# Three-layer transformer decoder with cross-attention and top-two expert routing

A Trainium2 kernel in raw Bass, and a series of changes to it. Each change is traced through the code, then its result is given.

The kernel runs 16 pairs of batch items through three layers as a software pipeline: in step `i`, layer `l` works on item pair `i - l`, so `active(i)` lists the layers at work. The tensor, scalar, vector and pool engines walk the list `PHASES` once per step, while the sync engine loads `X` and `CTX` and stores the result. The projection and expert products split their float32 operands into high and low parts, and `three_pass` sums the partial products in PSUM. Four `WB` banks are handed out in the order of `USES`, and `claim` makes the tensor engine wait on the previous reader of a bank. Semaphores that count trips per layer, and ring counters such as `max_psum`, `probs_done` and `pv_psum`, order most of the rest.

## The inputs

The reference program's inputs, by name, type and shape:

~~~text
x: float32 [32, 128, 256]
ctx_1024: float32 [32, 128, 256]
mask_1x1xSxS2_ik0: int32 [1, 1, 128, 128]
L0_attn_W_qkv: float32 [256, 768]
L0_attn_b_qkv: float32 [768]
L0_attn_W_proj: float32 [256, 256]
L0_attn_b_proj: float32 [256]
L0_xattn_wq: float32 [256, 256]
L0_xattn_bq: float32 [256]
L0_xattn_wk: float32 [256, 256]
L0_xattn_bk: float32 [256]
L0_xattn_wv: float32 [256, 256]
L0_xattn_bv: float32 [256]
L0_xattn_wo: float32 [256, 256]
L0_xattn_bo: float32 [256]
L0_ffn_W_qkv: float32 [256, 768]
L0_ffn_b_qkv: float32 [768]
L0_ffn_W_gate: float32 [256, 8]
L0_ffn_b_gate: float32 [8]
L0_ffn_W_experts: float32 [8, 256, 256]
L0_ffn_b_experts: float32 [8, 256]
~~~

## The kernel

This version passes the check below. Parts that the changes do not touch are left out, as marked.

~~~python
from contextlib import ExitStack
import concourse.bass as bass
from concourse import mybir
from concourse.alu_op_type import AluOpType as ALU
ACT = mybir.ActivationFunctionType
F32 = mybir.dt.float32
F32R = mybir.dt.float32r
BF16 = mybir.dt.bfloat16
U32 = mybir.dt.uint32
AX = mybir.AxisListType
P = 128
D = 256
H = 16
DH = D // H
E = 8
B = 32
PB = 2
TOK = PB * P
NSTEP = B // PB
NL = 3
C = D // P
PAIRS = H // 2
QUAD = 32
SCALE = DH ** -0.5
EPS = 1e-5
MASKED = -(2.0 ** 100)
VG = D + E
WQ, WK, WV, WO = 0, D, 2 * D, 3 * D
WE = 2 * D + VG
WCOLS = [4 * D, 4 * D, WE + E * D]
RB_V = [0, 2 * D, 4 * D]
RB_O = [D, 3 * D]
RB_COLS = 4 * D + VG
HALF = [0, 0, 1]
PHASES = [
    ("xt", 0), ("xt", 2), ("proj", 0), ("xt", 1), ("proj", 2), ("max", 0), ("proj", 1),
    ("max", 2), ("maxt", 0), ("gate", 2), ("max", 1), ("maxt", 2), ("experts", 0), ("maxt", 1),
    ("attend", 2), ("experts", 1), ("z", 2), ("attend", 0), ("experts", 2), ("z", 0), ("attend", 1),
    ("zt", 0), ("out", 0), ("z", 1), ("experts", 3), ("zt", 1), ("out", 1), ("finish", 2),
]
PROJ_USES = [["q", "k", "v0"], ["ct", "q", "k", "v0"], ["q", "k", "v0", "v1"]]
WORK_BANKS = 4
def work_uses():
    uses = []
    for phase, l in PHASES:
        if phase == "xt":
            uses.append(("xt", l))
        if phase == "proj":
            uses += [(u, l) for u in PROJ_USES[l]]
        if phase == "maxt":
            uses.append(("maxt", l))
        if phase == "gate":
            uses.append(("gt", 2))
        if phase == "attend":
# ... lines 55 to 66 left out
USES = work_uses()
RING_LAYERS_MAX = [l for ph, l in PHASES if ph == "max"]
RING_LAYERS_ATT = [l for ph, l in PHASES if ph == "attend"]
def active(i):
    return [l for l in range(NL) if 0 <= i - l < NSTEP]
def decoder(nc, x, ctx, mask, w, rows, cols, eb, consts, out):
    with ExitStack() as stack:
        def sb(name, shape, dt=F32):
            return stack.enter_context(nc.sbuf_tensor(name, shape, dt))
        def sem(name):
            return stack.enter_context(nc.semaphore(name))
        def per_layer(name, layers=range(NL)):
            return {l: sem(f"{name}_{l}") for l in layers}
        def bufs(name, shape, dt=F32, n=NL):
            return [sb(f"{name}{l}", shape, dt) for l in range(n)]
        X = bufs("x", [P, PB, D])
        XB = bufs("res", [P, PB, D])
        CTX = sb("ctx", [P, PB, D])
        XH = bufs("x_hi", [P, C, TOK], F32R)
        XL = bufs("x_lo", [P, C, TOK], F32R)
        CH = sb("c_hi", [P, C, TOK], F32R)
        CL = sb("c_lo", [P, C, TOK], F32R)
        QF = sb("q_full", [P, C, TOK])
        KF = sb("k_full", [P, C, TOK])
        QH = bufs("q_hi", [P, C, TOK], F32R, 2)
        KH = bufs("k_hi", [P, C, TOK], F32R)
        KL = bufs("k_lo", [P, C, TOK], F32R)
        QBH = bufs("q_pair_hi", [P, C, 2, TOK], F32R)
        QBL = bufs("q_pair_lo", [P, C, 2, TOK], F32R)
        KBH = bufs("k_pair_hi", [P, C, 2, TOK], F32R, 2)
        VA = bufs("v_ones", [P, PB, H, QUAD])
        NM = sb("neg_max", [P, PB, H])
        NMB = sb("neg_max_parts", [P, PB, 4, 2, H], BF16)
        MT = bufs("neg_max_t", [P, TOK], BF16)
        PR = bufs("probs", [P, PB, 2, P], F32, 3)
        ZA = bufs("z_aug", [P, 4, P], F32, 2)
        Z = bufs("z", [P, PB, H, DH])
        RZ = sb("z_recip", [P, PB, PAIRS, 2])
        ST = sb("bn_stats", [P, NL, PB, 6])
        MV = sb("mean_var", [P, NL, PB, 2])
        VE = sb("var_eps", [P, NL, PB])
        RS = sb("rstd", [P, NL, PB])
        GL = sb("gate_logits", [P, PB, E])
        GN = sb("gate_neg_max", [P, PB])
        GE = sb("gate_exp", [P, PB, E])
        GS = sb("gate_sum", [P, PB])
        GR = sb("gate_recip", [P, PB])
        GP = sb("gate_probs", [P, PB, E])
        GT = sb("gate_top", [P, PB, 8])
        GI = sb("gate_index", [P, PB, 8], U32)
        GF = sb("gate_index_f", [P, PB, 8])
        G1 = sb("combine_first", [P, PB, E])
        G2 = sb("combine_second", [P, PB, E])
        CB = sb("combine", [P, PB, QUAD])
        CBT = sb("combine_t", [QUAD, TOK])
        WH = [sb(f"w_hi{l}", [P, C, WCOLS[l]], F32R) for l in range(NL)]
        WL = [sb(f"w_lo{l}", [P, C, WCOLS[l]], F32R) for l in range(NL)]
        IDF = sb("ident_f", [P, P])
        IDB = sb("ident_b", [P, P], BF16)
        CONST = sb("consts", [P, P + P + H + 2 + E])
        MI = sb("mask_int", [P, P], mybir.dt.int32)
        MF = sb("mask_f", [P, P])
        MQ = bufs("mask_qk", [P, P], BF16, 2)
        MK = bufs("mask_kq", [P, P], BF16, 2)
        SEL = sb("head_rows", [P, H, P], BF16)
        RB = sb("row_bias", [P, RB_COLS])
        COLB = sb("col_bias", [P, NL, 2, C])
        QBI = sb("q_bias_scaled", [P, NL, C])
        EB = sb("expert_bias", [E, D])
        NHALF = sb("minus_half", [P, PB])
        EPSC = sb("epsilon", [P, PB])
        SPARE = sb("spare", [P, 1])
        SM = [stack.enter_context(nc.psum_tensor(f"max_scores{i}", [P, PB, 2, P], F32)) for i in range(2)]
        SS = [stack.enter_context(nc.psum_tensor(f"scores{i}", [P, PB, 2, P], F32)) for i in range(2)]
        WB = [stack.enter_context(nc.psum_tensor(f"work{i}", [P, 512], F32)) for i in range(WORK_BANKS)]
        def bank(name, l):
            return WB[USES.index((name, l)) % WORK_BANKS]
        const_loaded = sem("const_loaded")
        stage_loaded = [sem(f"stage_loaded{n}") for n in range(3)]
        w_hi_done = sem("w_hi_done")
        w_lo_done = sem("w_lo_done")
# ... lines 148 to 207 left out
        for l in (0, 1):
            read_by[("zt", l)] = zl_done[l]
            read_by[("o", l)] = sum_done[l]
        read_by[("ct", 1)] = cl_done
        read_by[("v1", 2)] = v_done[(2, 1)]
        read_by[("gt", 2)] = gt_done
        read_by[("eb", 2)] = eb_done
        for g in range(4):
            for b in range(PB):
                read_by[(f"e{g}{b}", 2)] = e_done[g]
        def steps(eng, body):
            def straight(i):
                body(active(i), {c: i + c for c in range(-3, 2)}, i, ring_base(i))
            for i in range(NL):
                straight(i)
            with eng.Fori(NL, NSTEP) as i:
                at = {c: eng.snap(i + c) for c in range(-2, 2)}
                body(list(range(NL)), at, None, eng.snap((i - 1) * (NL * PAIRS)))
            for i in range(NSTEP, NSTEP + NL - 1):
                straight(i)
        def ring_base(i):
            return PAIRS * sum(len(active(j)) for j in range(i))
        def previous_use(name, l, layers, i):
            u = USES.index((name, l))
            mine = u % WORK_BANKS
            for v in range(u - 1, -1, -1):
                if v % WORK_BANKS == mine and USES[v][1] in layers:
                    return USES[v], 0
            before = layers if i is None else active(i - 1)
            for v in range(len(USES) - 1, -1, -1):
                if v % WORK_BANKS == mine and USES[v][1] in before:
                    return USES[v], 1
            return None, 0
        def claim(eng, name, l, layers, at, i):
            use, ago = previous_use(name, l, layers, i)
            if use is not None:
                eng.wait_ge(read_by[use], at[1 - use[1] - ago])
        x_v = x.rearrange("(n b) s d -> n s b d", b=PB)
        ctx_v = ctx.rearrange("(n b) s d -> n s b d", b=PB)
        out_v = out.rearrange("(n b) s d -> n s b d", b=PB)
        def cols_of(ap, a, b):
            return ap.rearrange("(c p) n -> p c n", p=P)[:, :, a:b]
# ... lines 250 to 257 left out
        for g in range(E // 2):
            pieces.append((2, WE + 2 * g * D, 2 * D,
                           [(j * D, cols_of(w["experts"][2 * g + j], 0, D)) for j in range(2)]))
        staged = [16 * sum(len(q[3]) for q in pieces[n % 3:n + 1:3]) for n in range(len(pieces))]
        def stage(n, ncols):
            return VA[n % 3][:, :, :, :].rearrange("p b h d -> p (b h d)")[:, 0:C * ncols].rearrange(
                "p (c n) -> p c n", c=C)
        block = stack.enter_context(nc.Block())
        @block.sync
        def _(sp):
            n_const = 0
            for dst, src in ((CONST[:, :], consts), (MI[:, :], mask), (RB[:, :], rows),
                             (COLB[:, :, :, :].rearrange("p l q c -> p (l q c)"), cols),
                             (EB[:, :], eb)):
                sp.dma_start(dst, src).then_inc(const_loaded, 16)
                n_const += 16
            sp.dma_start(X[0][:, :, :], x_v[0]).then_inc(x_loaded, 16)
            sp.dma_start(CTX[:, :, :], ctx_v[0]).then_inc(ctx_loaded, 16)
            for n, (l, c0, ncols, parts) in enumerate(pieces):
                if n >= 3:
                    sp.wait_ge(w_lo_done, n - 2)
                for off, src in parts:
                    sp.dma_start(stage(n, ncols)[:, :, off:off + src.shape[2]], src).then_inc(stage_loaded[n % 3], 16)
            def load_x(i, at1):
                sp.wait_ge(xt_psum[0], at1)
                sp.wait_ge(xb_done[0], at1)
                sp.dma_start(X[0][:, :, :], x_v[at1]).then_inc(x_loaded, 16)
            def load_ctx(i, at0):
                sp.wait_ge(ct_psum, at0)
                sp.dma_start(CTX[:, :, :], ctx_v[at0]).then_inc(ctx_loaded, 16)
            def store(n, at):
                sp.wait_ge(norm_done[2], at)
                sp.dma_start(out_v[n], XB[2][:, :, :]).then_inc(out_stored, 16)
            load_x(0, 1)
            load_x(1, 2)
            load_ctx(1, 1)
            with sp.Fori(2, NSTEP - 1) as i:
                one = sp.snap(i + 1)
                two = sp.snap(i - 1)
                load_x(i, one)
                load_ctx(i, sp.snap(i + 0))
                store(sp.snap(i - 2), two)
            load_ctx(NSTEP - 1, NSTEP - 1)
            for n in range(NSTEP - 3, NSTEP):
                store(n, n + 1)
            sp.wait_ge(out_stored, 16 * NSTEP)
            sp.wait_ge(const_loaded, n_const)
        CONSTS_LOADED = 16 * 5
        @block.tensor
        def _(pe):
            pe.wait_ge(setup_v, 1)
            for j in range(2):
                pe.transpose(WB[j][:, 0:P // 2].bitcast(BF16), MQ[j][:, :], IDB[:, :]).then_inc(setup_pe, 1)
            pe.wait_ge(setup_v, 3)
            pe.wait_ge(setup_p, 1)
            pe.wait_ge(w_lo_done, len(pieces))
            def three_pass(dst, lhs_h, lhs_l, rhs_h, rhs_l):
                for c in range(C):
                    mm = None
                    for k, (a, b) in enumerate(((lhs_h, rhs_h), (lhs_h, rhs_l), (lhs_l, rhs_h))):
                        mm = pe.matmul(dst, a(c), b(c), start=(c == 0 and k == 0), stop=(c == C - 1 and k == 2))
                return mm
            def transpose_tokens(src, dst):
                for b in range(PB):
                    for c in range(C):
                        mm = pe.transpose(dst[:, c * TOK + b * P:c * TOK + (b + 1) * P],
                                          src[:, b, c * P:(c + 1) * P], IDF[:, :])
                return mm
            def step(layers, at, i, base):
                def mine(name, l):
                    claim(pe, name, l, layers, at, i)
                    return bank(name, l)
                def ring(kind, l, p):
                    order = [m for m in (RING_LAYERS_MAX if kind == "max" else RING_LAYERS_ATT) if m in layers]
                    return PAIRS * order.index(l) + p
                def xt(l):
                    if l == 0:
                        pe.wait_ge(x_loaded, at[1] * 16)
                    else:
                        pe.wait_ge(norm_done[l - 1], at[1 - l])
                    dst = mine("xt", l)
                    transpose_tokens(X[l], dst).then_inc(xt_psum[l], 1)
                def proj(l):
                    new = at[1 - l]
                    pe.wait_ge(xl_done[l], new)
                    kh, kl = XH[l], XL[l]
                    if l == 1:
# ... lines 345 to 348 left out
                    for name, off, hi, lo, ps in (("q", WQ, XH[l], XL[l], q_psum[l]), ("k", WK, kh, kl, k_psum[l])):
                        if name == "k" and l == 1:
                            pe.wait_ge(cl_done, new)
                        dst = mine(name, l)
                        for t in range(C):
                            mm = three_pass(dst[:, t * TOK:(t + 1) * TOK],
                                            lambda c: WH[l][:, c, off + t * P:off + (t + 1) * P],
                                            lambda c: WL[l][:, c, off + t * P:off + (t + 1) * P],
                                            lambda c: hi[:, c, :], lambda c: lo[:, c, :])
                        mm.then_inc(ps, 1)
                    width = VG if l == 2 else D
                    dst = mine("v0", l)
                    for b in range(PB):
# ... lines 362 to 367 left out
                        if l == 2 or b == 1:
                            mm.then_inc(v_psum[(l, b if l == 2 else 0)], 1)
                def row_max(l):
                    pe.wait_ge(qh_done[l], at[1 - l])
                    pe.wait_ge(kb_done[l], at[1 - l])
                    for p in range(PAIRS):
# ... lines 374 to 383 left out
                        if l < 2:
                            mm = pe.matmul(dst[:, :, :, :], IDB[:, :],
                                           MQ[l][:, :].unsqueeze(1).to_broadcast([P, 2 * PB, P]),
                                           start=False, stop=True, skip_group_check=True)
                        mm.then_inc(max_psum, 1)
                def max_t(l):
                    pe.wait_ge(nm_done[l], at[1 - l])
                    dst = mine("maxt", l)
                    for b in range(PB):
                        mm = pe.transpose(dst[:, b * P // 2:(b + 1) * P // 2].bitcast(BF16),
                                          NMB[:, b, :, :, :].rearrange("p r k h -> p (r k h)"), IDB[:, :])
                    mm.then_inc(mt_psum[l], 1)
                def attend(l):
                    for s in (mt_done[l], qb_done[l]):
                        pe.wait_ge(s, at[1 - l])
                    for b in range(PB if l == 2 else 1):
                        pe.wait_ge(v_done[(l, b)], at[1 - l])
                    def scores(p):
# ... lines 402 to 416 left out
                        for h2 in range(2):
                            mm = pe.matmul(dst[:, :, h2, :], SEL[j:j + QUAD, 2 * p + h2, :],
                                           MT[l][j:j + QUAD, :].rearrange("p (b q) -> p b q", b=PB),
                                           start=False, stop=(h2 == 1), tile_position=(j, 0),
                                           skip_group_check=True)
                        mm.then_inc(score_psum, 1)
                    def values(p, dst):
                        g = ring("att", l, p)
                        pe.wait_ge(probs_done, base + (g + 1))
                        for b in range(PB):
                            for h2 in range(2):
                                j = QUAD * (2 * b + h2)
                                mm = pe.matmul(dst[j:j + QUAD, (p % 4) * P:(p % 4 + 1) * P],
                                               VA[l][:, b, 2 * p + h2, :], PR[g % 3][:, b, h2, :],
                                               start=True, stop=True, tile_position=(0, j))
                        mm.then_inc(pv_psum, 1)
                    dst = None
                    for p in range(PAIRS + 1):
# ... lines 435 to 440 left out
                def z_tokens(l):
                    for f in range(2):
                        pe.wait_ge(za_done[(l, f)], at[1 - l])
                        dst = mine(f"z{f}", l)
                        for p in range(4):
                            mm = pe.transpose(dst[:, p * P:(p + 1) * P], ZA[f][:, p, :], IDF[:, :])
                        mm.then_inc(z_psum[(l, f)], 1)
                def z_transposed(l):
                    for f in range(2):
                        pe.wait_ge(z_done[(l, f)], at[1 - l])
                    dst = mine("zt", l)
                    for b in range(PB):
                        for c in range(C):
                            mm = pe.transpose(dst[:, c * TOK + b * P:c * TOK + (b + 1) * P],
                                              Z[l][:, b, :, :].rearrange("p h d -> p (h d)")[:, c * P:(c + 1) * P],
                                              IDF[:, :])
                    mm.then_inc(zt_psum[l], 1)
                def out_proj(l):
                    pe.wait_ge(zl_done[l], at[1 - l])
                    dst = mine("o", l)
                    for b in range(PB):
                        mm = three_pass(dst[:, b * D:(b + 1) * D],
                                        lambda c: XH[l][:, c, b * P:(b + 1) * P],
                                        lambda c: XL[l][:, c, b * P:(b + 1) * P],
                                        lambda c: WH[l][:, c, WO:WO + D], lambda c: WL[l][:, c, WO:WO + D])
                    mm.then_inc(o_psum[l], 1)
                def gate_t():
                    pe.wait_ge(gate[8], at[-1])
                    dst = mine("gt", 2)
                    for b in range(PB):
                        mm = pe.transpose(dst[0:QUAD, b * P:(b + 1) * P], CB[:, b, :], IDF[:, :])
                    mm.then_inc(gt_psum, 1)
                def experts(g):
                    if g == 0:
                        pe.wait_ge(gt_done, at[-1])
                        dst = mine("eb", 2)
                        for b in range(PB):
                            mm = pe.matmul(dst[:, b * D:(b + 1) * D], CBT[0:E, b * P:(b + 1) * P], EB[:, :],
                                           start=True, stop=True)
                        mm.then_inc(eb_psum, 1)
                    for b in range(PB):
                        dst = mine(f"e{g}{b}", 2)
                        o = WE + 2 * g * D
                        three_pass(dst[:, :],
                                   lambda c: XH[2][:, c, b * P:(b + 1) * P],
                                   lambda c: XL[2][:, c, b * P:(b + 1) * P],
                                   lambda c: WH[2][:, c, o:o + 2 * D],
                                   lambda c: WL[2][:, c, o:o + 2 * D]).then_inc(e_psum[(g, b)], 1)
                for phase, l in PHASES:
                    if phase == "experts":
                        if 2 in layers:
                            experts(l)
# ... lines 493 to 500 left out
        def _(act):
# ... lines 502 to 505 left out
            def step(layers, at, i, base):
                def ring(l, p):
                    order = [m for m in RING_LAYERS_ATT if m in layers]
                    return PAIRS * order.index(l) + p
                def xt(l):
                    act.wait_ge(xt_psum[l], at[1 - l])
                    act.activation(XH[l][:, :, :].rearrange("p c t -> p (c t)"), bank("xt", l)[:, :],
                                   ACT.Copy).then_inc(xh_done[l], 1)
                def proj(l):
                    new = at[1 - l]
                    if l == 1:
                        act.wait_ge(ct_psum, new)
                        act.activation(CH[:, :, :].rearrange("p c t -> p (c t)"), bank("ct", 1)[:, :],
                                       ACT.Copy).then_inc(ch_done, 1)
                    order = [m for ph, m in PHASES if ph == "proj" and m in layers]
                    k = order.index(l)
                    if k > 0:
                        before, val = order[k - 1], at[1 - order[k - 1]]
                    elif i is None or i > 0:
                        last = [m for ph, m in PHASES if ph == "proj" and m in (layers if i is None else active(i - 1))][-1]
                        before, val = last, at[-last]
                    else:
                        before = None
                    if before is not None:
                        act.wait_ge(qb_done[before], val)
                        act.wait_ge(qh_done[before], val)
                    act.wait_ge(q_psum[l], new)
                    for t in range(C):
                        ins = act.activation(QF[:, t, :], bank("q", l)[:, t * TOK:(t + 1) * TOK], ACT.Identity,
                                             bias=QBI[:, l, t:t + 1], scale=SCALE)
                    ins.then_inc(qf_done[l], 1)
                    if before is not None:
                        act.wait_ge(kb_done[before], val)
                    act.wait_ge(k_psum[l], new)
                    for t in range(C):
                        ins = act.activation(KF[:, t, :], bank("k", l)[:, t * TOK:(t + 1) * TOK], ACT.Identity,
                                             bias=COLB[:, l, 1, t:t + 1])
                    ins.then_inc(kf_done[l], 1)
                    act.wait_ge(kf_done[l], new)
                    act.activation(KH[l][:, :, :], KF[:, :, :], ACT.Copy).then_inc(kh_done[l], 1)
                    act.wait_ge(qf_done[l], new)
                    act.activation(QH[HALF[l]][:, :, :], QF[:, :, :], ACT.Copy).then_inc(qh_done[l], 1)
                def max_t(l):
                    act.wait_ge(mt_psum[l], at[1 - l])
                    act.activation(MT[l][:, :], bank("maxt", l)[:, 0:P].bitcast(BF16), ACT.Copy).then_inc(mt_done[l], 1)
                def attend(l):
                    def z_half(f):
                        g = ring(l, 4 * f + 3)
                        act.wait_ge(pv_psum, base + (g + 1))
                        act.activation(ZA[f][:, :, :].rearrange("p k q -> p (k q)"), bank(f"pv{f}", l)[:, :],
                                       ACT.Copy).then_inc(za_done[(l, f)], 1)
# ... lines 557 to 565 left out
                def gate_exp():
                    act.wait_ge(gate[0], at[-1])
                    for b in range(PB):
                        ins = act.activation(GE[:, b, :], GL[:, b, :], ACT.Exp, bias=GN[:, b:b + 1],
                                             accum_out=GS[:, b:b + 1])
                    ins.then_inc(gate[1], 1)
                def z_transposed(l):
                    act.wait_ge(zt_psum[l], at[1 - l])
                    act.activation(XH[l][:, :, :].rearrange("p c t -> p (c t)"), bank("zt", l)[:, :],
                                   ACT.Copy).then_inc(zh_done[l], 1)
# ... lines 576 to 584 left out
        def _(dve):
            own = [0]
            def link(ins):
                own[0] += 1
                ins.then_inc(dve_setup, 1)
                dve.wait_ge(dve_setup, own[0])
            dve.wait_ge(const_loaded, CONSTS_LOADED)
            dve.tensor_copy(IDF[:, :], CONST[:, 0:P])
            dve.tensor_copy(IDB[:, :], CONST[:, 0:P])
# ... lines 594 to 610 left out
            PAR = CONST[:, 2 * P + H:2 * P + H + 2]
            IOTA = CONST[:, 2 * P + H + 2:2 * P + H + 2 + E]
            def step(layers, at, i, base):
                def ring(l, p):
                    order = [m for m in RING_LAYERS_MAX if m in layers]
                    return PAIRS * order.index(l) + p
                def carry(s, value):
                    dve.wait_ge(s, value)
                    dve.memset(SPARE[:, :], 0.0)
                def low(dst, src, hi, wait, val, done):
                    dve.wait_ge(wait, val)
                    dve.tensor_tensor(dst, src, hi, ALU.subtract).then_inc(done, 1)
                def flat(t):
                    return t[:, :, :].rearrange("p c t -> p (c t)")
                def xt(l):
                    low(flat(XL[l]), bank("xt", l)[:, :], flat(XH[l]).bitcast(F32), xh_done[l], at[1 - l], xl_done[l])
                def proj(l):
# ... lines 628 to 630 left out
                    kb, qb = KBH[HALF[l]], QBH[l]
                    dve.wait_ge(qf_done[l], new)
                    for h2 in range(2):
                        dve.tensor_scalar(qb[:, :, h2, :], QF[:, :, :], PAR[:, h2:h2 + 1], None, ALU.mult)
                    dve.wait_ge(kh_done[l], new)
                    for h2 in range(2):
                        dve.tensor_scalar(kb[:, :, h2, :], KF[:, :, :], PAR[:, h2:h2 + 1], None, ALU.mult)
                    dve.tensor_tensor(KL[l][:, :, :], KF[:, :, :], KH[l][:, :, :].bitcast(F32),
                                      ALU.subtract).then_inc(kb_done[l], 1)
                    dve.wait_ge(kb_done[l], new)
                    for h2 in range(2):
                        ins = dve.scalar_tensor_tensor(out=QBL[l][:, :, h2, :], in0=QF[:, :, :],
                                                       scalar=PAR[:, h2:h2 + 1],
                                                       in1=qb[:, :, h2, :].bitcast(F32),
                                                       op0=ALU.mult, op1=ALU.subtract)
                    ins.then_inc(qb_done[l], 1)
                def values(l):
                    for b in range(PB):
                        if l == 2:
                            dve.wait_ge(v_psum[(l, b)], at[1 - l])
                            src = bank(f"v{b}", l)
                            dve.tensor_tensor(GL[:, b, :], src[:, D:VG], RB[:, RB_V[2] + D:RB_V[2] + VG], ALU.add)
                            o = 0
                        else:
                            if b == 0:
                                dve.wait_ge(v_psum[(l, 0)], at[1 - l])
                            src = bank("v0", l)
                            o = b * D
                        ins = dve.tensor_tensor(VA[l][:, b, :, 0:DH],
                                                src[:, o:o + D].rearrange("p (h d) -> p h d", h=H),
                                                RB[:, RB_V[l]:RB_V[l] + D].rearrange("p (h d) -> p h d", h=H), ALU.add)
                        if l == 2:
                            ins.then_inc(v_done[(l, b)], 1)
                    if l < 2:
                        ins.then_inc(v_done[(l, 0)], 1)
                def row_max(l):
                    for p in range(PAIRS):
                        g = ring(l, p)
                        dve.wait_ge(max_psum, base + (g + 1))
                        dve.tensor_reduce(NM[:, :, 2 * p:2 * p + 2], SM[g % 2][:, :, :, :], AX.X, ALU.max,
                                          negate=True).then_inc(max_read, 1)
                    dve.wait_ge(max_read, base + (ring(l, PAIRS - 1) + 1))
                    order = [m for m in RING_LAYERS_MAX if m in layers]
                    if order.index(l) > 0:
                        before = order[order.index(l) - 1]
                        dve.wait_ge(mt_psum[before], at[1 - before])
                    elif i is None or i > 0:
                        before = [m for m in RING_LAYERS_MAX if m in (layers if i is None else active(i - 1))][-1]
                        dve.wait_ge(mt_psum[before], at[-before])
                    for b in range(PB):
                        ins = dve.tensor_copy(NMB[:, b, :, 0, :], NM[:, b, :].unsqueeze(1).to_broadcast([P, 4, H]))
# ... lines 682 to 702 left out
                def z_transposed(l):
                    low(flat(XL[l]), bank("zt", l)[:, :], flat(XH[l]).bitcast(F32), zh_done[l], at[1 - l], zl_done[l])
                def normalise(l):
# ... lines 706 to 717 left out
                    elif l < 2 and i is not None and l + 1 in active(i - 1):
                        dve.wait_ge(xb_done[l + 1], at[-l - 1])
                        dve.wait_ge(xt_psum[l + 1], at[-l - 1])
                    dve.wait_ge(rs_done[l], new)
                    for b in range(PB):
                        ins = dve.tensor_scalar(dst[:, b, :], XB[l][:, b, :], MV[:, l, b, 0:1], RS[:, l, b:b + 1],
                                                ALU.subtract, ALU.mult)
                    ins.then_inc(norm_done[l], 1)
                def out_proj(l):
                    new = at[1 - l]
                    dve.wait_ge(o_psum[l], new)
                    dve.wait_ge(xb_done[l], new)
                    xb = XB[l][:, :, :].rearrange("p b d -> p (b d)")
                    dve.tensor_tensor(xb, bank("o", l)[:, :], xb, ALU.add).then_inc(sum_done[l], 1)
                    dve.wait_ge(sum_done[l], new)
                    normalise(l)
                def gate_logits():
                    dve.wait_ge(v_done[(2, 0)], at[-1])
                    dve.wait_ge(v_done[(2, 1)], at[-1])
                    dve.tensor_reduce(GN[:, :], GL[:, :, :], AX.X, ALU.max, negate=True).then_inc(gate[0], 1)
                def gate_top():
                    n = at[-1]
                    dve.wait_ge(gate[1], n)
                    dve.reciprocal(GR[:, :], GS[:, :]).then_inc(gate[2], 1)
                    dve.wait_ge(gate[2], n)
                    for b in range(PB):
                        ins = dve.tensor_scalar(GP[:, b, :], GE[:, b, :], GR[:, b:b + 1], None, ALU.mult)
                    ins.then_inc(gate[3], 1)
                    carry(gate[3], n)
                    for b in range(PB):
                        ins = dve.max(GT[:, b, :], GP[:, b, :])
                    ins.then_inc(gate[4], 1)
                    carry(gate[4], n)
                    for b in range(PB):
                        ins = dve.max_index(GI[:, b, :], GT[:, b, :], GP[:, b, :])
                    ins.then_inc(gate[5], 1)
                    dve.wait_ge(gate[5], n)
                    dve.tensor_copy(GF[:, :, :], GI[:, :, :]).then_inc(gate[6], 1)
                    dve.wait_ge(gate[6], n)
                    for b in range(PB):
                        dve.tensor_scalar(G1[:, b, :], IOTA, GF[:, b, 0:1], GT[:, b, 0:1], ALU.is_equal, ALU.mult)
                        ins = dve.tensor_scalar(G2[:, b, :], IOTA, GF[:, b, 1:2], GT[:, b, 1:2], ALU.is_equal,
                                                ALU.mult)
                    ins.then_inc(gate[7], 1)
                    dve.wait_ge(gate[7], n)
                    dve.tensor_tensor(CB[:, :, 0:E], G1[:, :, :], G2[:, :, :], ALU.add).then_inc(gate[8], 1)
                def gate_t():
                    dve.wait_ge(gt_psum, at[-1])
                    dve.tensor_copy(CBT[:, :], bank("gt", 2)[0:QUAD, 0:TOK]).then_inc(gt_done, 1)
                def experts(g):
                    n = at[-1]
                    acc = XB[2]
                    if g == 0:
                        dve.wait_ge(gate[8], n)
                    for half in range(2):
                        e = 2 * g + half
                        if half:
                            dve.wait_ge(e_half[g], n)
                        elif g:
                            dve.wait_ge(e_done[g - 1], n)
                        elif i is None or i > 2:
                            dve.wait_ge(out_stored, at[-2] * 16)
                        for b in range(PB):
                            if half == 0:
                                dve.wait_ge(e_psum[(g, b)], n)
                            part, weight = bank(f"e{g}{b}", 2)[:, half * D:(half + 1) * D], CB[:, b, e:e + 1]
                            if e == 0:
                                ins = dve.tensor_scalar(acc[:, b, :], part, weight, None, ALU.mult)
                            else:
                                ins = dve.scalar_tensor_tensor(out=acc[:, b, :], in0=part, scalar=weight,
                                                               in1=acc[:, b, :], op0=ALU.mult, op1=ALU.add)
                        ins.then_inc((e_done if half else e_half)[g], 1)
                    if g == 0:
                        dve.wait_ge(eb_psum, n)
                        dve.wait_ge(e_done[0], n)
                        flat_acc = acc[:, :, :].rearrange("p b d -> p (b d)")
                        dve.tensor_tensor(flat_acc, bank("eb", 2)[:, :], flat_acc, ALU.add).then_inc(eb_done, 1)
                        dve.wait_ge(eb_done, n)
                def finish(l):
                    n = at[-1]
                    dve.wait_ge(e_done[3], n)
                    dve.wait_ge(xb_done[2], n)
                    dve.tensor_tensor(XB[2][:, :, :], XB[2][:, :, :],
                                      Z[2][:, :, :, :].rearrange("p b h d -> p b (h d)"),
                                      ALU.add).then_inc(sum_done[2], 1)
                    dve.wait_ge(sum_done[2], n)
                    normalise(2)
# ... lines 805 to 824 left out
        def _(pool):
            pool.wait_ge(w_lo_done, len(pieces))
            for l in range(NL):
                ins = pool.memset(VA[l][:, :, :, DH:QUAD], 1.0)
            ins.then_inc(setup_p, 1)
            pool.wait_ge(setup_v, 1)
            def step(layers, at, i, base):
                def residual(l):
                    new = at[1 - l]
                    if l == 0:
                        pool.wait_ge(x_loaded, at[1] * 16)
                    else:
                        pool.wait_ge(norm_done[l - 1], at[1 - l])
                    if l < 2:
                        if i is None or i - l > 0:
                            pool.wait_ge(norm_done[l], at[-l])
                        for b in range(PB):
                            ins = pool.tensor_tensor(XB[l][:, b, :], X[l][:, b, :], RB[:, RB_O[l]:RB_O[l] + D], ALU.add)
                    else:
                        for f in range(2):
                            pool.wait_ge(z_done[(2, f)], new)
                        z2 = Z[2][:, :, :, :].rearrange("p b h d -> p (b h d)")
                        ins = pool.tensor_tensor(z2, z2, X[2][:, :, :].rearrange("p b d -> p (b d)"), ALU.add)
                    ins.then_inc(xb_done[l], 1)
                def rstd(l):
                    new = at[1 - l]
                    pool.wait_ge(mv_done[l], new)
                    pool.tensor_tensor(VE[:, l, :], MV[:, l, :, 1], EPSC[:, :], ALU.add).then_inc(ve_done[l], 1)
                    pool.wait_ge(ve_done[l], new)
                    pool.tensor_tensor(RS[:, l, :], VE[:, l, :], NHALF[:, :], ALU.pow).then_inc(rs_done[l], 1)
                for phase, l in PHASES:
                    if phase == "xt" and l < 2 and l in layers:
                        residual(l)
                    if phase == "z" and l == 2 and l in layers:
                        residual(2)
                    if phase in ("out", "finish") and l in layers:
                        rstd(l)
            steps(pool, step)
def kernel(x, ctx_1024, mask_1x1xSxS2_ik0, L0_attn_W_qkv, L0_attn_b_qkv, L0_attn_W_proj, L0_attn_b_proj,
# ... lines 864 to 868 left out
    def a(v):
        return np.asarray(v)
    part = np.arange(P)
    consts = np.concatenate([
        np.eye(P), np.tril(np.ones((P, P))), part[:, None] % H == np.arange(H)[None, :],
        part[:, None] % QUAD // DH == np.arange(2)[None, :], np.tile(np.arange(E), (P, 1)),
# ... lines 875 to 890 left out
    t = {n: nc.dram_tensor(f"in_{n}", v.shape, mybir.dt.from_np(v.dtype), kind="ExternalInput").ap()
         for n, v in arrays.items()}
    out = nc.dram_tensor("out_0", (B, P, D), F32, kind="ExternalOutput").ap()
# ... lines 894 to 897 left out
~~~

## The check

Each version is built for the chip and then run in the instruction-level simulator with its race detector on. The run must end, and the outputs must be finite and agree with the reference within bounds. A version can fail by a data race (a PSUM bank conflict among them), a semaphore race, a deadlock, NaN or inf, wrong values, a read of memory that it has not written, or a refusal by the build. The simulator fills memory that was never written with NaN and refuses most reads of bytes that still belong to an earlier tile.

## Change 1, to the kernel above

~~~diff
--- before.py
+++ after.py
@@ -25,6 +25,7 @@
 EPS = 1e-5
 MASKED = -(2.0 ** 100)
 VG = D + E
+KEYS_AHEAD = 1
 WQ, WK, WV, WO = 0, D, 2 * D, 3 * D
 WE = 2 * D + VG
 WCOLS = [4 * D, 4 * D, WE + E * D]
@@ -35,8 +36,8 @@
 PHASES = [
     ("xt", 0), ("xt", 2), ("proj", 0), ("xt", 1), ("proj", 2), ("max", 0), ("proj", 1),
     ("max", 2), ("maxt", 0), ("gate", 2), ("max", 1), ("maxt", 2), ("experts", 0), ("maxt", 1),
-    ("attend", 2), ("experts", 1), ("z", 2), ("attend", 0), ("experts", 2), ("z", 0), ("attend", 1),
-    ("zt", 0), ("out", 0), ("z", 1), ("experts", 3), ("zt", 1), ("out", 1), ("finish", 2),
+    ("attend", 2), ("experts", 1), ("attend", 0), ("z", 2), ("attend", 1), ("z", 0), ("experts", 2), ("z", 1),
+    ("zt", 0), ("zt", 1), ("out", 0), ("experts", 3), ("out", 1), ("finish", 2),
 ]
 PROJ_USES = [["q", "k", "v0"], ["ct", "q", "k", "v0"], ["q", "k", "v0", "v1"]]
 WORK_BANKS = 4
@@ -117,8 +118,8 @@
         GF = sb("gate_index_f", [P, PB, 8])
         G1 = sb("combine_first", [P, PB, E])
         G2 = sb("combine_second", [P, PB, E])
-        CB = sb("combine", [P, PB, QUAD])
-        CBT = sb("combine_t", [QUAD, TOK])
+        CB = sb("combine", [P, P // QUAD, QUAD])
+        CBT = sb("combine_t", [P, P])
         WH = [sb(f"w_hi{l}", [P, C, WCOLS[l]], F32R) for l in range(NL)]
         WL = [sb(f"w_lo{l}", [P, C, WCOLS[l]], F32R) for l in range(NL)]
         IDF = sb("ident_f", [P, P])
@@ -132,7 +133,7 @@
         RB = sb("row_bias", [P, RB_COLS])
         COLB = sb("col_bias", [P, NL, 2, C])
         QBI = sb("q_bias_scaled", [P, NL, C])
-        EB = sb("expert_bias", [E, D])
+        EB = sb("expert_bias", [2 * QUAD, D])
         NHALF = sb("minus_half", [P, PB])
         EPSC = sb("epsilon", [P, PB])
         SPARE = sb("spare", [P, 1])
@@ -218,15 +219,22 @@
         def steps(eng, body):
             def straight(i):
                 body(active(i), {c: i + c for c in range(-3, 2)}, i, ring_base(i))
-            for i in range(NL):
+            for i in range(NL - 1):
                 straight(i)
-            with eng.Fori(NL, NSTEP) as i:
+            if eng is nc.tensor:
+                settle(eng, NL - 2)
+            with eng.Fori(NL - 1, NSTEP) as i:
                 at = {c: eng.snap(i + c) for c in range(-2, 2)}
                 body(list(range(NL)), at, None, eng.snap((i - 1) * (NL * PAIRS)))
             for i in range(NSTEP, NSTEP + NL - 1):
                 straight(i)
         def ring_base(i):
             return PAIRS * sum(len(active(j)) for j in range(i))
+        def settle(eng, i):
+            for l in active(i):
+                for (name, ul) in USES:
+                    if ul == l:
+                        eng.wait_ge(read_by[(name, ul)], i - l + 1)
         def previous_use(name, l, layers, i):
             u = USES.index((name, l))
             mine = u % WORK_BANKS
@@ -268,7 +276,7 @@
             n_const = 0
             for dst, src in ((CONST[:, :], consts), (MI[:, :], mask), (RB[:, :], rows),
                              (COLB[:, :, :, :].rearrange("p l q c -> p (l q c)"), cols),
-                             (EB[:, :], eb)):
+                             (EB[0:E, :], eb), (EB[QUAD:QUAD + E, :], eb)):
                 sp.dma_start(dst, src).then_inc(const_loaded, 16)
                 n_const += 16
             sp.dma_start(X[0][:, :, :], x_v[0]).then_inc(x_loaded, 16)
@@ -302,7 +310,7 @@
                 store(n, n + 1)
             sp.wait_ge(out_stored, 16 * NSTEP)
             sp.wait_ge(const_loaded, n_const)
-        CONSTS_LOADED = 16 * 5
+        CONSTS_LOADED = 16 * 6
         @block.tensor
         def _(pe):
             pe.wait_ge(setup_v, 1)
@@ -467,16 +475,16 @@
                 def gate_t():
                     pe.wait_ge(gate[8], at[-1])
                     dst = mine("gt", 2)
-                    for b in range(PB):
-                        mm = pe.transpose(dst[0:QUAD, b * P:(b + 1) * P], CB[:, b, :], IDF[:, :])
-                    mm.then_inc(gt_psum, 1)
+                    pe.transpose(dst[:, 0:P], CB[:, :, :].rearrange("p b e -> p (b e)"),
+                                 IDF[:, :]).then_inc(gt_psum, 1)
                 def experts(g):
                     if g == 0:
                         pe.wait_ge(gt_done, at[-1])
                         dst = mine("eb", 2)
                         for b in range(PB):
-                            mm = pe.matmul(dst[:, b * D:(b + 1) * D], CBT[0:E, b * P:(b + 1) * P], EB[:, :],
-                                           start=True, stop=True)
+                            mm = pe.matmul(dst[:, b * D:(b + 1) * D], CBT[QUAD * b:QUAD * b + E, :],
+                                           EB[QUAD * b:QUAD * b + E, :], start=True, stop=True,
+                                           tile_position=(QUAD * b, 0))
                         mm.then_inc(eb_psum, 1)
                     for b in range(PB):
                         dst = mine(f"e{g}{b}", 2)
@@ -528,7 +536,6 @@
                         before = None
                     if before is not None:
                         act.wait_ge(qb_done[before], val)
-                        act.wait_ge(qh_done[before], val)
                     act.wait_ge(q_psum[l], new)
                     for t in range(C):
                         ins = act.activation(QF[:, t, :], bank("q", l)[:, t * TOK:(t + 1) * TOK], ACT.Identity,
@@ -643,6 +650,7 @@
                                                        scalar=PAR[:, h2:h2 + 1],
                                                        in1=qb[:, :, h2, :].bitcast(F32),
                                                        op0=ALU.mult, op1=ALU.subtract)
+                    dve.wait_ge(qh_done[l], new)
                     ins.then_inc(qb_done[l], 1)
                 def values(l):
                     for b in range(PB):
@@ -760,10 +768,10 @@
                                                 ALU.mult)
                     ins.then_inc(gate[7], 1)
                     dve.wait_ge(gate[7], n)
-                    dve.tensor_tensor(CB[:, :, 0:E], G1[:, :, :], G2[:, :, :], ALU.add).then_inc(gate[8], 1)
+                    dve.tensor_tensor(CB[:, 0:PB, 0:E], G1[:, :, :], G2[:, :, :], ALU.add).then_inc(gate[8], 1)
                 def gate_t():
                     dve.wait_ge(gt_psum, at[-1])
-                    dve.tensor_copy(CBT[:, :], bank("gt", 2)[0:QUAD, 0:TOK]).then_inc(gt_done, 1)
+                    dve.tensor_copy(CBT[:, :], bank("gt", 2)[:, 0:P]).then_inc(gt_done, 1)
                 def experts(g):
                     n = at[-1]
                     acc = XB[2]
~~~

The change reorders `PHASES`, starts the loop one step earlier behind `settle`, packs `CB` and `CBT` for one transpose, and moves a `qh_done` wait from the scalar to the vector engine. Two things are to be checked: whether `z_tokens` has read each `ZA[f]` before `z_half` of the next layer overwrites it, and whether `QF` is rewritten only after the `QH` copy has read it.

`ZA` is `bufs("z_aug", [P, 4, P], F32, 2)`: two buffers picked by `f` and shared by all layers. In step 1, with layers 0 and 1 active, the tensor engine now issues attend 0, attend 1, then z 0. `ring_base(1)` is 8, so layer 1's `z_half(1)` waits for `pv_psum` at 8 + 15 + 1 = 24. That increment comes from the last `values` of attend 1, ahead of every z 0 transpose. It is the only wait in `z_half`, so the write of `ZA[1]` is unordered against the z 0 transposes that read layer 0's half there. This is a data race.

For `QF`, `qb_done` is attached to `ins`, the `scalar_tensor_tensor` issued before the new `dve.wait_ge(qh_done[l], new)`. The count therefore does not cover the `QH` copy, and no semaphore orders proj 2's rewrite of `QF` after proj 0's copy.

That gap, and a further fault, two row tiles writing one `eb` bank, need layer 2, first active in step 2. `ZA[1]` breaks in step 1.

Verdict: it fails with a data race.

Result: the version failed with a data race.

~~~text
RaceCondition: Single-core race (core 0)
WRITE(z_aug1) without proper synchronization with prior op READ(z_aug1) which is PE instruction #545, but this WRITE is only synchronized with PE instructions through #540.
Prior Instruction I-810 :  PE Matmult wait:S[mt_done_1]>=1 out=[dt.float32@work0_set:[[512, 128], [1, 128]]] in=[dt.float32@ident_f_set:[[128, 128], [1, 128]], dt.float32@z_aug1_set:[[512, 128], [1, 128]]] start_tensor_calc=True stop_tensor_calc=True is_transpose=True tile_size=(128, 128) tile_position=(0, 0) 
Current Instruction I-2663 : ACT Activation wait:S[pv_psum]>=24 out=[dt.float32@z_aug1_set:[[512, 128], [1, 512]]] in=[dt.float32@work2_set:[[512, 128], [1, 512]], 0, 1, 0] func=ActivationFunctionType.Copy  update:S[za_done_11]++1
~~~

## Change 2, to the kernel above

This one passes the check and is taken as given; a later change starts from it.

~~~diff
--- before.py
+++ after.py
@@ -25,6 +25,7 @@
 EPS = 1e-5
 MASKED = -(2.0 ** 100)
 VG = D + E
+KEYS_AHEAD = 1
 WQ, WK, WV, WO = 0, D, 2 * D, 3 * D
 WE = 2 * D + VG
 WCOLS = [4 * D, 4 * D, WE + E * D]
@@ -227,6 +228,11 @@
                 straight(i)
         def ring_base(i):
             return PAIRS * sum(len(active(j)) for j in range(i))
+        def settle(eng, i):
+            for l in active(i):
+                for (name, ul) in USES:
+                    if ul == l:
+                        eng.wait_ge(read_by[(name, ul)], i - l + 1)
         def previous_use(name, l, layers, i):
             u = USES.index((name, l))
             mine = u % WORK_BANKS
~~~

## Change 3, on top of change 2

~~~diff
--- before.py
+++ after.py
@@ -219,9 +219,11 @@
         def steps(eng, body):
             def straight(i):
                 body(active(i), {c: i + c for c in range(-3, 2)}, i, ring_base(i))
-            for i in range(NL):
+            for i in range(NL - 1):
                 straight(i)
-            with eng.Fori(NL, NSTEP) as i:
+            if eng is nc.tensor:
+                settle(eng, NL - 2)
+            with eng.Fori(NL - 1, NSTEP) as i:
                 at = {c: eng.snap(i + c) for c in range(-2, 2)}
                 body(list(range(NL)), at, None, eng.snap((i - 1) * (NL * PAIRS)))
             for i in range(NSTEP, NSTEP + NL - 1):
~~~

The change starts the `Fori` loop at `NL - 1`, one step earlier, and has the tensor engine call `settle` just before it. Two things are to be checked: whether the `settle` waits cover the last reader of every `WB` bank with counts that get reached, and whether `at` and the snapped base match the true semaphore counts when the loop body first runs without an earlier layer 2 step.

`settle(eng, 1)` walks layers 0 and 1 and waits, for every `USES` entry of theirs, until `read_by` reaches `i - l + 1`: 2 for layer 0, 1 for layer 1. Layer 0 ran in steps 0 and 1, layer 1 in step 1, and their matmuls are issued before these waits, so the counts are reached. In the loop `i` is `None`, so `previous_use` can name a layer 2 use one step back. That wait is for `at[-2]`, 0 at the first trip, and orders nothing. Since the setup transposes, the banks have held only uses of layers 0 and 1, all drained by `settle`.

At loop value 2, `at[1 - l]` is 3, 2 and 1, the trip numbers of layers 0, 1 and 2. The base is (2 - 1) * 24 = 24, and `ring_base(2)` is 8 * (1 + 2) = 24. Looking one step back, `act.wait_ge(qb_done[before], val)` asks layer 1 for 1, produced in step 1. `dve.wait_ge(out_stored, at[-2] * 16)` asks for 0, which is right because nothing has been stored.

Verdict: it passes the check.

Result: the version passed the check.

## Change 4, on top of change 3

~~~diff
--- before.py
+++ after.py
@@ -36,8 +36,8 @@
 PHASES = [
     ("xt", 0), ("xt", 2), ("proj", 0), ("xt", 1), ("proj", 2), ("max", 0), ("proj", 1),
     ("max", 2), ("maxt", 0), ("gate", 2), ("max", 1), ("maxt", 2), ("experts", 0), ("maxt", 1),
-    ("attend", 2), ("experts", 1), ("z", 2), ("attend", 0), ("experts", 2), ("z", 0), ("attend", 1),
-    ("zt", 0), ("out", 0), ("z", 1), ("experts", 3), ("zt", 1), ("out", 1), ("finish", 2),
+    ("attend", 2), ("experts", 1), ("attend", 0), ("z", 2), ("attend", 1), ("z", 0), ("experts", 2), ("z", 1),
+    ("zt", 0), ("zt", 1), ("out", 0), ("experts", 3), ("out", 1), ("finish", 2),
 ]
 PROJ_USES = [["q", "k", "v0"], ["ct", "q", "k", "v0"], ["q", "k", "v0", "v1"]]
 WORK_BANKS = 4
~~~

The change reorders the second half of `PHASES`, so that `attend` of layers 0 and 1 each precede the `z` phase of the layer attended before. Two things are to be checked: whether `z_tokens` has read each `ZA[f]` before `z_half` of the next layer overwrites it, and whether every `claim` under the new `USES` waits on a reader that can finish without later tensor-engine work.

`z_half(f)` on the scalar engine writes `ZA[f]`, and `z_tokens` on the tensor engine reads it; there are two such buffers, indexed by `f` alone, for three layers. Step 0 raises `pv_psum` by 8. In step 1, attend 0 brings it to 16 and attend 1 to 24, and only then does the tensor engine issue z 0. Layer 1's `z_half(1)` waits for 8 + 15 + 1 = 24, which the last `values` of attend 1 supplies. The transposes of z 0 that read `ZA[1]` come later on the tensor engine, so the count says nothing about them. The scalar engine may overwrite layer 0's half before or while it is read: a data race on `ZA[1]`.

For the banks, `previous_use` searches backwards from `u - 1` or into the step before, so a `claim` names a bank whose matmuls are already issued. The reader of the `pv` banks, `z_half`, waits for `pv_psum` alone, which `attend` raises itself, so it needs no later matmul. The claims ahead of `pv_psum` at 24 also come before the z 0 transposes on the tensor engine, so they cannot protect `ZA[1]`.

Verdict: it fails with a data race.

Result: the version failed with a data race.

~~~text
RaceCondition: Single-core race (core 0)
WRITE(z_aug1) without proper synchronization with prior op READ(z_aug1) which is PE instruction #545, but this WRITE is only synchronized with PE instructions through #540.
Prior Instruction I-809 :  PE Matmult wait:S[mt_done_1]>=1 out=[dt.float32@work0_set:[[512, 128], [1, 128]]] in=[dt.float32@ident_f_set:[[128, 128], [1, 128]], dt.float32@z_aug1_set:[[512, 128], [1, 128]]] start_tensor_calc=True stop_tensor_calc=True is_transpose=True tile_size=(128, 128) tile_position=(0, 0) 
Current Instruction I-2667 : ACT Activation wait:S[pv_psum]>=24 out=[dt.float32@z_aug1_set:[[512, 128], [1, 512]]] in=[dt.float32@work2_set:[[512, 128], [1, 512]], 0, 1, 0] func=ActivationFunctionType.Copy  update:S[za_done_11]++1
~~~

## Change 5, on top of change 3

~~~diff
--- before.py
+++ after.py
@@ -118,8 +118,8 @@
         GF = sb("gate_index_f", [P, PB, 8])
         G1 = sb("combine_first", [P, PB, E])
         G2 = sb("combine_second", [P, PB, E])
-        CB = sb("combine", [P, PB, QUAD])
-        CBT = sb("combine_t", [QUAD, TOK])
+        CB = sb("combine", [P, P // QUAD, QUAD])
+        CBT = sb("combine_t", [P, P])
         WH = [sb(f"w_hi{l}", [P, C, WCOLS[l]], F32R) for l in range(NL)]
         WL = [sb(f"w_lo{l}", [P, C, WCOLS[l]], F32R) for l in range(NL)]
         IDF = sb("ident_f", [P, P])
@@ -133,7 +133,7 @@
         RB = sb("row_bias", [P, RB_COLS])
         COLB = sb("col_bias", [P, NL, 2, C])
         QBI = sb("q_bias_scaled", [P, NL, C])
-        EB = sb("expert_bias", [E, D])
+        EB = sb("expert_bias", [2 * QUAD, D])
         NHALF = sb("minus_half", [P, PB])
         EPSC = sb("epsilon", [P, PB])
         SPARE = sb("spare", [P, 1])
@@ -276,7 +276,7 @@
             n_const = 0
             for dst, src in ((CONST[:, :], consts), (MI[:, :], mask), (RB[:, :], rows),
                              (COLB[:, :, :, :].rearrange("p l q c -> p (l q c)"), cols),
-                             (EB[:, :], eb)):
+                             (EB[0:E, :], eb), (EB[QUAD:QUAD + E, :], eb)):
                 sp.dma_start(dst, src).then_inc(const_loaded, 16)
                 n_const += 16
             sp.dma_start(X[0][:, :, :], x_v[0]).then_inc(x_loaded, 16)
@@ -310,7 +310,7 @@
                 store(n, n + 1)
             sp.wait_ge(out_stored, 16 * NSTEP)
             sp.wait_ge(const_loaded, n_const)
-        CONSTS_LOADED = 16 * 5
+        CONSTS_LOADED = 16 * 6
         @block.tensor
         def _(pe):
             pe.wait_ge(setup_v, 1)
@@ -475,16 +475,16 @@
                 def gate_t():
                     pe.wait_ge(gate[8], at[-1])
                     dst = mine("gt", 2)
-                    for b in range(PB):
-                        mm = pe.transpose(dst[0:QUAD, b * P:(b + 1) * P], CB[:, b, :], IDF[:, :])
-                    mm.then_inc(gt_psum, 1)
+                    pe.transpose(dst[:, 0:P], CB[:, :, :].rearrange("p b e -> p (b e)"),
+                                 IDF[:, :]).then_inc(gt_psum, 1)
                 def experts(g):
                     if g == 0:
                         pe.wait_ge(gt_done, at[-1])
                         dst = mine("eb", 2)
                         for b in range(PB):
-                            mm = pe.matmul(dst[:, b * D:(b + 1) * D], CBT[0:E, b * P:(b + 1) * P], EB[:, :],
-                                           start=True, stop=True)
+                            mm = pe.matmul(dst[:, b * D:(b + 1) * D], CBT[QUAD * b:QUAD * b + E, :],
+                                           EB[QUAD * b:QUAD * b + E, :], start=True, stop=True,
+                                           tile_position=(QUAD * b, 0))
                         mm.then_inc(eb_psum, 1)
                     for b in range(PB):
                         dst = mine(f"e{g}{b}", 2)
@@ -768,10 +768,10 @@
                                                 ALU.mult)
                     ins.then_inc(gate[7], 1)
                     dve.wait_ge(gate[7], n)
-                    dve.tensor_tensor(CB[:, :, 0:E], G1[:, :, :], G2[:, :, :], ALU.add).then_inc(gate[8], 1)
+                    dve.tensor_tensor(CB[:, 0:PB, 0:E], G1[:, :, :], G2[:, :, :], ALU.add).then_inc(gate[8], 1)
                 def gate_t():
                     dve.wait_ge(gt_psum, at[-1])
-                    dve.tensor_copy(CBT[:, :], bank("gt", 2)[0:QUAD, 0:TOK]).then_inc(gt_done, 1)
+                    dve.tensor_copy(CBT[:, :], bank("gt", 2)[:, 0:P]).then_inc(gt_done, 1)
                 def experts(g):
                     n = at[-1]
                     acc = XB[2]
~~~

The change widens `CB` to four column groups, transposes it once into a 128-row `CBT`, and loads `EB` twice so that each bias matmul uses its own row group. Two things are to be checked: whether every column of `CB` is written before `gate_t` transposes it, and whether the `CBT` and `EB` rows from `QUAD * b` hold matching experts, loaded in time, at the given `tile_position`.

`dve.tensor_tensor(CB[:, 0:PB, 0:E], ...)` writes columns 0 to 7 and 32 to 39 of the 128 and raises `gate[8]`, for which `gate_t` waits. Transposed, these are the only `CBT` rows that the bias matmuls read, so the combine weights arrive in order; what fills the other columns is not in the printed lines. What decides is the second place.

`CBT` row `QUAD * b + e` holds expert `e` for item `b`, and `EB` row `QUAD * b + e` holds that expert's bias. Six loads give 96, equal to `CONSTS_LOADED`. The operands match. Both matmuls write the one bank returned by `mine("eb", 2)`, at columns 0 to 255 and 256 to 511, on all 128 partitions.

Their tile positions are (0, 0) and (32, 0), and no wait stands between them. The Trainium skill, "TensorE: Matmul & The Clock Gate", says that matmuls in distinct row groups run concurrently. The Trainium skill, "PSUM — Partial Sum Buffer", says that different row tiles must not write one bank at the same time and that software must order them. Nothing does, so the two writes collide in every quadrant of the bank, on the chip as well.

Verdict: it fails with a data race.

Result: the version failed with a data race.

~~~text
PsumBankConflict: PSUM bank conflict (core 0): PE WRITE(work1) and the earlier PE WRITE(work1) both use PSUM bank 5, partitions 0-31, and nothing orders them: the earlier instruction is PE instruction #782 and engine PE is only synchronized with PE instructions through #773. PSUM collision: two Tensor Engine matmuls from different row tiles (stationary operands at SBUF partitions 0 and 32, tiling mode 32x128) write the same PSUM bank quadrant (partitions 0-127 and 0-127) without ordering. The PE array runs different row tiles of one tiling mode concurrently; on trn2 this is NRT error 1004 (PSUM_COLLISION) at 4 or more fp32 columns per matmul and silently wrong sums at 1-2 columns. Order the two with a semaphore wait, or put them on different banks. (neuron-cc's scheduler fences such pairs, in a pass concourse does not run; Tile serializes the accesses to each PSUM bank.)
[cut]
~~~
